# A change to a kernel

A Trainium2 kernel in raw Bass for eight cores. Each change is traced through the code before it is run; then its result is given, and at the end why.

## The inputs

From the reference program:

~~~python
kernel_name = 'mk_conv_seq_d1_conv_nchw512_6cd7ee'
_drawn_inputs = setup_inputs
def setup_inputs(seed: int = 0):
    np.random.seed(seed)
    _w = jnp.asarray
    def _rec_inputs():
        import jax
        import jax.numpy as jnp
        _gk = jax.random.key(seed)
        x = -9.26e-05 + 0.9999 * jax.random.normal(jax.random.fold_in(_gk, 1), (8, 512, 96, 96), jnp.float32)
        return x
    x = _rec_inputs()
    def _L0_conv_setup():
        import jax, jax.numpy as jnp
        import numpy as np
        C = 512
        CQK = C // 8
        key = jax.random.key(seed)
        ks = jax.random.split(key, 8)
        x = jax.random.normal(ks[0], (8, C, 96, 96), dtype=jnp.float32)
        wq = jax.random.normal(ks[1], (CQK, C), dtype=jnp.float32) * 0.02
        bq = jnp.zeros((CQK,), dtype=jnp.float32)
        wk = jax.random.normal(ks[2], (CQK, C), dtype=jnp.float32) * 0.02
        bk = jnp.zeros((CQK,), dtype=jnp.float32)
        wv = jax.random.normal(ks[3], (C, C), dtype=jnp.float32) * 0.02
        bv = jnp.zeros((C,), dtype=jnp.float32)
        gamma = jnp.ones((1,), dtype=jnp.float32) * 0.5
        return {'x': x, 'wq': wq, 'bq': bq, 'wk': wk, 'bk': bk, 'wv': wv, 'bv': bv, 'gamma': gamma}
    _L0_conv_all = _L0_conv_setup()
    _L0_conv_in = {k: v for k, v in _L0_conv_all.items() if k in ('wq', 'bq', 'wk', 'bk', 'wv', 'bv', 'gamma', )}
    del _L0_conv_all
    return {
        "x": x,
        "L0_conv_wq": _L0_conv_in["wq"],
        "L0_conv_bq": _L0_conv_in["bq"],
        "L0_conv_wk": _L0_conv_in["wk"],
        "L0_conv_bk": _L0_conv_in["bk"],
        "L0_conv_wv": _L0_conv_in["wv"],
        "L0_conv_bv": _L0_conv_in["bv"],
        "L0_conv_gamma": _L0_conv_in["gamma"],
    }
def setup_inputs(seed=0):
    import zlib
    import numpy as np
    out = dict(_drawn_inputs(seed))
    spreads = {'L0_conv_bq': (0.0, 0.299), 'L0_conv_bk': (0.0, 0.8), 'L0_conv_bv': (0.0, 0.1)}
    factors = {}
    for name, (base, spread) in spreads.items():
        noise = np.random.default_rng([zlib.crc32(name.encode()), seed]).standard_normal(out[name].shape)
        drawn = base * np.exp(spread * noise) if base else spread * noise
        out[name] = jnp.asarray(drawn.astype(out[name].dtype))
    for name, factor in factors.items():
        out[name] = (out[name] * factor).astype(out[name].dtype)
    return out
~~~

## The kernel

This version passes the check below.

~~~python
from contextlib import ExitStack
import concourse.bass as bass
from concourse import mybir
ALU = mybir.AluOpType
ACT = mybir.ActivationFunctionType
AX_X = mybir.AxisListType.X
F32 = mybir.dt.float32
F32R = mybir.dt.float32r
P = 128
def build(nc, x_cols, x_pix, x_grp, wqk_t, bqk, wv_t, bv, gamma, out):
    C, W, H = x_cols.shape
    CQK = wqk_t.shape[1] // 2
    KT = C // P
    L = H
    PIX = H * W
    LINES = 4
    UP = LINES * L
    COLS = W // LINES
    ROWS = H // LINES
    UNITS = COLS + ROWS
    KEPT = 4
    TURNED = 6
    AHEAD = 6
    EARLY = 3
    FIRST = 2
    BLOCK = 32
    HALF = P // 2
    SLOTS = 6
    TAIL = 4
    TERMS = 3
    ON_PE = range(W // 4 - 2, W // 4 + 2)
    assert H == W and 2 * CQK == P and C % P == 0 and W % LINES == 0 and UP <= 512 and LINES == KT == 4
    x_blocks = x_grp.rearrange("(k p) g w j -> p k (g w j)", p=P)
    x_col_blocks = x_cols.rearrange("(k p) w h -> p k (w h)", p=P)
    out_blocks = out.rearrange("(k p) g w j -> p k (g w j)", p=P)
    wv_tiles = wv_t.rearrange("(k p) c -> p k c", p=P)
    with ExitStack() as ctx:
        def sb(name, shape, dt=F32, stack=ctx):
            return stack.enter_context(nc.sbuf_tensor(name, shape, dt))
        def ps(name):
            return ctx.enter_context(nc.psum_tensor(name, [P, 512], F32))
        def sem(name):
            return ctx.enter_context(nc.semaphore(name))
        with ExitStack() as columns_only:
            wqk_hi = sb("wqk_hi", [P, KT, P], F32R, columns_only)
            x_hi = sb("x_hi", [P, KT, UP], F32R, columns_only)
            x_lo = sb("x_lo", [P, KT, UP], F32R, columns_only)
            arrivals = sb("arrivals", [P, KT * C], F32, columns_only)
            probs_turned_odd = sb("probs_turned_odd", [P, LINES, L], F32, columns_only)
            x_turned_more = sb("x_turned_more", [P, TURNED - KEPT, C], F32, columns_only)
            wqk_lo = sb("wqk_lo", [P, KT, P], F32R, columns_only)
        wv_hi = sb("wv_hi", [P, KT, C], F32R)
        wv_lo = sb("wv_lo", [P, KT, C], F32R)
        y_hi = sb("y_hi", [P, KT, UP], F32R)
        y_lo = sb("y_lo", [P, KT, UP], F32R)
        beyond_columns = sb("beyond_columns", [P, KT * C + UP + 2 * C - 2 * KT * UP])
        ident = beyond_columns[0:L, 0:L]
        wv_raw = arrivals[:, :].rearrange("p (k c) -> p k c", k=KT)
        y = sb("y", [P, KT, PIX])
        qk = sb("qk", [P, PIX])
        wqk_raw = y[:, 0, (EARLY + 1) * UP:(EARLY + 1) * UP + KT * P].rearrange("p (k c) -> p k c", k=KT)
        x_early = [None] + [y[:, :, t * UP:(t + 1) * UP] for t in range(1, EARLY + 1)]
        k_line = sb("k_line", [P, UP])
        qk_line = sb("qk_line", [P, UP])
        x_turned = sb("x_turned", [P, KEPT, C])
        probs = sb("probs", [L, LINES, L])
        probs_turned_even = sb("probs_turned_even", [P, LINES, L])
        small = sb("small", [P, 2 + 2 * KT + 3 * LINES])
        bqk_col = small[:, 0:1]
        gamma_col = small[:, 1:2]
        bv_col = small[:, 2:2 + KT]
        bias_col = small[:, 2 + KT:2 + 2 * KT]
        neg_max, row_sum, row_inv = [
            small[0:L, 2 + 2 * KT + LINES * n:2 + 2 * KT + LINES * (n + 1)] for n in range(3)]
        def chunk(t, k):
            return (t if t == 0 else t - EARLY) * KT + k
        def chunk_at(n):
            return (0 if n < KT else n // KT + EARLY), n % KT
        x_slots = ([arrivals[:, s * UP:(s + 1) * UP] for s in range(SLOTS - 1)] + [qk_line[:, :]]
                   + [qk[:, (COLS - TAIL + s) * UP:(COLS - TAIL + s + 1) * UP] for s in range(TAIL)])
        x_slot, chunk_before = [], []
        filled = [-1] * len(x_slots)
        for n in range((COLS - EARLY) * KT):
            free = range(len(x_slots)) if chunk_at(n)[0] <= COLS - TAIL else range(SLOTS)
            s = min(free, key=lambda s: filled[s])
            x_slot.append(s)
            chunk_before.append(filled[s])
            filled[s] = n
        v_ps = [ps("v_ps%d" % m) for m in range(KT)]
        y_ps = [ps("y_ps0"), ps("y_ps1"), ps("y_ps2")]
        score_banks = [ps("score_bank"), v_ps[1]]
        qk_ps = [bank[:, 0:UP] for bank in (v_ps[0], y_ps[2])]
        score_ps = [bank[0:L, 0:UP].rearrange("h (j g) -> h j g", j=LINES) for bank in score_banks]
        place = [u % 2 if u <= COLS else 0 for u in range(UNITS)]
        scores_of = [score_ps[n] for n in place]
        on_top = [1 if n and u < ON_PE[0] else 0 for u, n in enumerate(place)]
        pixel_rows = [[slice(0, L), slice(P - L, P)][n] for n in on_top]
        summed_rows = [[slice(0, L), slice(0, P)][n] for n in on_top]
        turned_of = [[probs_turned_even, probs_turned_odd][n] for n in place]
        def unit_before(u):
            return next((n for n in range(u - 1, -1, -1) if place[n] == place[u]), None)
        y_bank = [[y_ps[0], y_ps[1], v_ps[2], v_ps[3]][line % 4] if line < W else y_ps[line % 3]
                  for line in range(W + H)]
        def line_before(line):
            return next((n for n in range(line - 1, -1, -1) if y_bank[n] is y_bank[line]), None)
        def turned_slot(line):
            return line % TURNED if line < W + LINES else line % KEPT
        def turned_line_before(line):
            return next((n for n in range(line - 1, -1, -1) if turned_slot(n) == turned_slot(line)), None)
        def turned_fills(line):
            return sum(turned_slot(n) == turned_slot(line) for n in range(line + 1))
        def x_turned_of(line):
            slot = turned_slot(line)
            return x_turned[:, slot, :] if slot < KEPT else x_turned_more[:, slot - KEPT, :]
        def y_tile(line):
            return y_bank[line][:, 0:KT * L].rearrange("p (k g) -> p k g", k=KT)
        def y_by_group(line):
            return y_bank[line][:, 0:KT * L].rearrange("p (k g j) -> p k g j", k=KT, j=LINES)
        wqk_in, small_in = sem("wqk_in"), sem("small_in")
        wv_in = [sem("wv_in%d" % k) for k in range(KT)]
        x_arrived = [sem("x_arrived%d" % s) for s in range(SLOTS + TAIL)]
        x_early_in = [None] + [[sem("x_early_in%d_%d" % (t, k)) for k in range(KT)] for t in range(1, EARLY + 1)]
        turned_in = [sem("turned_in%d" % n) for n in range(TURNED)]
        rest_in = [sem("rest_in0"), sem("rest_in1")]
        out_stored = sem("out_stored")
        x_hi_used, proj_done = sem("x_hi_used"), sem("proj_done")
        scores_done, mix_done = sem("scores_done"), sem("mix_done")
        y_used, v_done = sem("y_used"), sem("v_done")
        wv_hi_done = sem("wv_hi_done")
        x_hi_done, qk_out, exp_done, row_staged, y_hi_done = (
            sem("x_hi_done"), sem("qk_out"), sem("exp_done"), sem("row_staged"), sem("y_hi_done"))
        wqk_hi_done, wqk_lo_done = sem("wqk_hi_done"), sem("wqk_lo_done")
        first_x_lo_done, bias_done = sem("first_x_lo_done"), sem("bias_done")
        pad_zeroed = sem("pad_zeroed")
        max_done, inv_done, probs_done, turn_done = (
            sem("max_done"), sem("inv_done"), sem("probs_done"), sem("turn_done"))
        ident_ones, ident_made, turned_in_bank = sem("ident_ones"), sem("ident_made"), sem("turned_in_bank")
        column_staged, out_done = sem("column_staged"), sem("out_done")
        odd_y_out, y_out = sem("odd_y_out"), sem("y_out")
        def y_taken(line):
            if line < W:
                return (odd_y_out if line % 2 else y_out), line // 2 + 1
            return y_out, W // 2 + line - W + 1
        wv_lo_done = sem("wv_lo_done")
        x_lo_done, y_lo_done = sem("x_lo_done"), sem("y_lo_done")
        def x_split(t, k):
            if t < FIRST:
                return first_x_lo_done, t * KT + k + 1
            return x_lo_done, (t - FIRST) * KT + k + 1
        def x_of(t, k):
            return x_early[t][:, k, :] if 1 <= t <= EARLY else x_slots[x_slot[chunk(t, k)]]
        def group(g):
            return slice(g * UP, (g + 1) * UP)
        def y_column(line):
            return y[:, :, :].rearrange("p k (g w j) -> p k g w j", w=W, j=LINES)[:, :, :, line, :]
        def y_row(row):
            return y[:, :, group(row // LINES)].rearrange("p k (w j) -> p k w j", j=LINES)[:, :, :, row % LINES]
        def by_rows(t, g):
            return t.rearrange("p (w h) -> p h w", h=H)[:, g * LINES:(g + 1) * LINES, :]
        block = ctx.enter_context(nc.Block())
        @block.sync
        def _(sp):
            def load_x(t, k):
                n = chunk(t, k)
                if chunk_before[n] >= 0:
                    sp.wait_ge(*x_split(*chunk_at(chunk_before[n])))
                sp.dma_start(x_slots[x_slot[n]], x_col_blocks[:, k, t * UP:(t + 1) * UP])\
                  .then_inc(x_arrived[x_slot[n]], 16)
            def load_early_x(t, k):
                sp.dma_start(x_early[t][:, k, :], x_col_blocks[:, k, t * UP:(t + 1) * UP])\
                  .then_inc(x_early_in[t][k], 16)
            def load_turned(line):
                if turned_line_before(line) is not None:
                    sp.wait_ge(mix_done, turned_line_before(line) + 1)
                pixels = x_pix[:, line, :] if line < W else x_pix[line - W, :, :]
                sp.dma_start(x_turned_of(line)[pixel_rows[line // LINES], :], pixels).then_inc(turned_in[turned_slot(line)], 16)
            def load_wv(k):
                sp.wait_ge(*x_split(COLS - 1, KT - 1))
                sp.dma_start(wv_raw[:, k, :], wv_tiles[:, k, :]).then_inc(wv_in[k], 16)
            def load_rest(g):
                sp.wait_ge(y_lo_done, (g + 1) * KT)
                sp.dma_start(y[:, :, group(g)], x_blocks[:, :, group(g)]).then_inc(rest_in[g % 2], 16)
            sp.dma_start(wqk_raw, wqk_t.rearrange("(k p) c -> p k c", p=P)).then_inc(wqk_in, 16)
            for k in range(KT):
                load_x(0, k)
            for k in range(KT - 1):
                load_early_x(1, k)
            sp.dma_start(bqk_col, bqk).then_inc(small_in, 16)
            sp.dma_start(bv_col, bv).then_inc(small_in, 16)
            sp.dma_start(gamma_col, gamma.to_broadcast([P, 1])).then_inc(small_in, 16)
            load_early_x(1, KT - 1)
            for k in range(KT):
                load_early_x(2, k)
            for n in range(LINES):
                load_early_x(3, n)
                load_turned(n)
            for n in range(LINES, TURNED):
                load_turned(n)
            for t in range(EARLY + 1, AHEAD):
                for k in range(KT):
                    load_x(t, k)
            for t in range(COLS):
                for j in range(LINES):
                    load_turned(t * LINES + j + TURNED)
                    if t + AHEAD < COLS - 2:
                        load_x(t + AHEAD, j)
                    elif COLS - 2 <= t + AHEAD - 1 < COLS:
                        load_x(t + AHEAD - 1, j)
                    if (COLS - 4) * LINES + 2 <= t * LINES + j < (COLS - 3) * LINES + 2:
                        load_wv(t * LINES + j - ((COLS - 4) * LINES + 2))
            for line in range(COLS * LINES + TURNED, (COLS + 2) * LINES):
                load_turned(line)
            for g in range(ROWS):
                if COLS + g + 2 < UNITS:
                    for j in range(LINES):
                        load_turned((COLS + g + 2) * LINES + j)
                if g == 0:
                    load_rest(0)
                for m in range(KT):
                    if m % 2 == 1 or g == ROWS - 1:
                        ms = slice(m, m + 1) if g == ROWS - 1 else slice(m - 1, m + 1)
                        sp.wait_ge(out_done, g * KT + m + 1)
                        sp.dma_start(out_blocks[:, ms, group(g)], y[:, ms, group(g)]).then_inc(out_stored, 16)
                if g < ROWS - 1:
                    load_rest(g + 1)
            sp.wait_ge(out_stored, 16 * (2 * (ROWS - 1) + KT))
        @block.tensor
        def _(pe):
            def project_hi(t, k):
                if t >= 2 and k == 0:
                    pe.wait_ge(qk_out, t - 1)
                for n, w in enumerate([wqk_hi, wqk_lo]):
                    if t == 0 and k == 0:
                        pe.wait_ge([wqk_hi_done, wqk_lo_done][n], 1)
                    if n == 0:
                        pe.wait_ge(x_hi_done, t * KT + k + 1)
                    mm = pe.matmul(qk_ps[t % 2], w[:, k, :], x_hi[:, k, :], start=(k == 0 and n == 0), stop=False)
                mm.then_inc(x_hi_used, 1)
            def project_lo(t, k):
                pe.wait_ge(*x_split(t, k))
                pe.matmul(qk_ps[t % 2], wqk_hi[:, k, :], x_lo[:, k, :], start=False, stop=(k == KT - 1))\
                  .then_inc(proj_done, 1)
            def project(t, ks=range(KT)):
                for k in ks:
                    project_hi(t, k)
                    project_lo(t, k)
            def scores(u):
                if u == 0:
                    pe.wait_ge(pad_zeroed, 1)
                if unit_before(u) is not None:
                    pe.wait_ge(turn_done if unit_before(u) in ON_PE else probs_done, unit_before(u) + 1)
                if u < COLS:
                    pe.wait_ge(column_staged, u + 1)
                else:
                    pe.wait_ge(row_staged, u - COLS + 1)
                for j in range(LINES):
                    line = slice(j * L, (j + 1) * L)
                    q_over_k = qk[:, (u * LINES + j) * L:(u * LINES + j + 1) * L] if u < COLS else qk_line[:, line]
                    mm = pe.matmul(scores_of[u][:, j, :], q_over_k, k_line[:, line], start=True, stop=True)
                mm.then_inc(scores_done, 1)
            def turn(u):
                if u == ON_PE[0]:
                    pe.wait_ge(ident_made, 1)
                pe.wait_ge(probs_done, u + 1)
                for j in range(LINES):
                    mm = pe.transpose(scores_of[u][:, j, :], probs[:, j, :], ident)
                mm.then_inc(turned_in_bank, 1)
            def mix(u, j):
                line = u * LINES + j
                rows = summed_rows[u]
                if u == 1 and j == 0:
                    pe.wait_ge(pad_zeroed, 3)
                if j == 0:
                    pe.wait_ge(turn_done, u + 1)
                pe.wait_ge(turned_in[turned_slot(line)], turned_fills(line) * 16)
                if line_before(line) is not None:
                    pe.wait_ge(*y_taken(line_before(line)))
                for k in range(KT):
                    for low in range(0, P, HALF):
                        mm = pe.matmul(y_tile(line)[low:low + HALF, k, :],
                                       x_turned_of(line)[rows, k * P + low:k * P + low + HALF],
                                       turned_of[u][rows, j, :], start=True, stop=True)
                mm.then_inc(mix_done, 1)
            def values(g, k, m):
                if g == 0 and m == 0:
                    pe.wait_ge(wv_hi_done, k + 1)
                    pe.wait_ge(wv_lo_done, k + 1)
                if k == 0 and g >= 1:
                    pe.wait_ge(out_done, (g - 1) * KT + m + 1)
                for n, (w, ys) in enumerate([(wv_hi, y_hi), (wv_lo, y_hi), (wv_hi, y_lo)]):
                    if m == 0 and n == 0:
                        pe.wait_ge(y_hi_done, g * KT + k + 1)
                    if m == 0 and n == TERMS - 1:
                        pe.wait_ge(y_lo_done, g * KT + k + 1)
                    mm = pe.matmul(v_ps[m][:, 0:UP], w[:, k, m * P:(m + 1) * P], ys[:, k, :],
                                   start=(k == 0 and n == 0), stop=(k == KT - 1 and n == TERMS - 1))
                if k == KT - 1:
                    mm.then_inc(v_done, 1)
                elif m == KT - 1:
                    mm.then_inc(y_used, 1)
            project(0)
            project(1, range(0, 2))
            scores(0)
            project(1, range(2, KT))
            project(2)
            for j in range(LINES):
                mix(0, j)
                if j == 0:
                    scores(1)
                else:
                    project(3, [j - 1])
            scores(2)
            project(3, [KT - 1])
            mix(1, 0)
            project(4, [0])
            mix(1, 1)
            project(4, range(1, KT))
            scores(3)
            mix(1, 2)
            mix(1, 3)
            for t in range(2, COLS):
                if t < COLS - 1:
                    scores(t + 2)
                if t + 3 < COLS:
                    for k in range(KT):
                        project_hi(t + 3, k)
                    for k in range(KT):
                        project_lo(t + 3, k)
                if t + 1 in ON_PE:
                    turn(t + 1)
                for j in range(LINES):
                    mix(t, j)
            scores(COLS + 1)
            for j in range(LINES):
                mix(COLS, j)
            turn(COLS + 1)
            for g in range(ROWS - 1):
                u = COLS + g + 1
                for k in range(KT):
                    for m in range(KT):
                        values(g, k, m)
                    if k == 0:
                        if u + 1 < UNITS:
                            scores(u + 1)
                        for j in range(LINES):
                            mix(u, j)
            for m in range(KT):
                for k in range(KT):
                    values(ROWS - 1, k, m)
        @block.scalar
        def _(act):
            def split_x(t, k):
                if 1 <= t <= EARLY:
                    act.wait_ge(x_early_in[t][k], 16)
                else:
                    n = chunk(t, k)
                    act.wait_ge(x_arrived[x_slot[n]], x_slot[:n + 1].count(x_slot[n]) * 16)
                if t >= 1:
                    act.wait_ge(x_hi_used, (t - 1) * KT + k + 1)
                    act.wait_ge(*x_split(t - 1, k))
                act.copy(x_hi[:, k, :], x_of(t, k)).then_inc(x_hi_done, 1)
            def take_qk(t):
                act.wait_ge(proj_done, (t + 1) * KT)
                act.activation(qk[:, t * UP:(t + 1) * UP], qk_ps[t % 2], ACT.Identity, bias=bqk_col).then_inc(qk_out, 1)
            def take_column(line):
                act.wait_ge(mix_done, line + 1)
                if line == 1:
                    act.wait_ge(*x_split(EARLY, KT - 1))
                act.copy(y_column(line), y_by_group(line)).then_inc(odd_y_out, 1)
            def split_wv(k):
                act.wait_ge(wv_in[k], 16)
                act.wait_ge(proj_done, COLS * KT)
                act.activation(wv_hi[:, k, :], wv_raw[:, k, :], ACT.Copy, scale=gamma_col).then_inc(wv_hi_done, 1)
            def stage_q(g):
                if g == 0:
                    act.wait_ge(*x_split(COLS - 1, KT - 1))
                    act.wait_ge(qk_out, COLS)
                else:
                    act.wait_ge(scores_done, COLS + g)
                act.copy(qk_line[:, :].rearrange("p (j w) -> p j w", w=W), by_rows(qk[:, :], g))
            def stage_k(g):
                act.wait_ge(scores_done, COLS + g)
                act.copy(k_line[0:CQK, :].rearrange("p (j w) -> p j w", w=W), by_rows(qk[CQK:P, :], g))\
                   .then_inc(row_staged, 1)
            def exps(u):
                act.wait_ge(max_done, u + 1)
                for j in range(LINES):
                    e = act.activation(scores_of[u][:, j, :], scores_of[u][:, j, :], ACT.Exp, bias=neg_max[:, j:j + 1],
                                       accum_out=row_sum[:, j:j + 1])
                e.then_inc(exp_done, 1)
                if u != COLS + 1 and COLS <= u < UNITS - 1:
                    stage_q(u + 1 - COLS)
                    stage_k(u + 1 - COLS)
            def split_y(g, k):
                act.wait_ge(*y_taken(W + (g + 1) * LINES - 1))
                if g >= 1 and k < KT - 1:
                    act.wait_ge(y_used, (g - 1) * (KT - 1) + k + 1)
                elif g >= 1:
                    act.wait_ge(v_done, g * KT)
                else:
                    act.wait_ge(wv_lo_done, min(k + 2, KT))
                act.copy(y_hi[:, k, :], y[:, k, group(g)]).then_inc(y_hi_done, 1)
            for t in range(4):
                for k in range(KT):
                    if t == 1 and k == KT - 1:
                        act.wait_ge(small_in, 16 * 3)
                        take_qk(0)
                    split_x(t, k)
                    if t == 2 and k == 1:
                        exps(0)
                if t == 2:
                    take_qk(1)
                if t == 3:
                    take_qk(2)
                    exps(1)
            for t in range(COLS):
                if t == 0:
                    for k in range(KT):
                        split_x(t + 4, k)
                        if k == 1:
                            take_column(1)
                    take_qk(t + 3)
                    exps(t + 2)
                elif t == 1:
                    take_column(t * LINES - 1)
                    take_qk(t + 3)
                    split_x(t + 4, 0)
                    exps(t + 2)
                    take_column(t * LINES + 1)
                    for k in range(1, KT):
                        split_x(t + 4, k)
                else:
                    take_column(t * LINES - 1)
                    if t == COLS - 3:
                        stage_k(0)
                    if t < COLS - 1:
                        exps(t + 2)
                    if t + 3 < COLS:
                        take_qk(t + 3)
                    if t == COLS - 4:
                        stage_q(0)
                    if t + 4 < COLS:
                        split_x(t + 4, 0)
                    take_column(t * LINES + 1)
                    for k in range(1, KT):
                        if t + 4 < COLS:
                            split_x(t + 4, k)
                if t == COLS - 2:
                    split_wv(0)
                    split_wv(1)
            take_column(W - 1)
            exps(COLS + 1)
            split_y(0, 0)
            stage_q(2)
            stage_k(2)
            split_wv(2)
            split_y(0, 1)
            split_wv(3)
            split_y(0, 2)
            split_y(0, 3)
            for g in range(ROWS):
                u = COLS + g + 1
                if u + 1 < UNITS:
                    exps(u + 1)
                for k in range(KT):
                    if g + 1 < ROWS:
                        split_y(g + 1, k)
        @block.vector
        def _(dve):
            def split_x(t, k):
                dve.wait_ge(x_hi_done, t * KT + k + 1)
                if t >= 1:
                    dve.wait_ge(proj_done, (t - 1) * KT + k + 1)
                dve.tensor_tensor(x_lo[:, k, :], x_of(t, k), x_hi[:, k, :].bitcast(F32), ALU.subtract)\
                    .then_inc(first_x_lo_done, 1)
            def stage_column(t):
                dve.wait_ge(qk_out, t + 1)
                if t >= 1:
                    dve.wait_ge(scores_done, t)
                dve.tensor_copy(k_line[0:CQK, :], qk[CQK:P, t * UP:(t + 1) * UP]).then_inc(column_staged, 1)
            def row_max(u):
                dve.wait_ge(scores_done, u + 1)
                dve.tensor_reduce(neg_max, scores_of[u], AX_X, ALU.max, negate=True).then_inc(max_done, 1)
            def divide(u):
                dve.wait_ge(exp_done, u + 1)
                dve.reciprocal(row_inv, row_sum).then_inc(inv_done, 1)
                dve.wait_ge(inv_done, u + 1)
                if u >= 1:
                    dve.wait_ge(turn_done, u)
                dve.tensor_tensor(probs[:, :, :], scores_of[u],
                                  row_inv.rearrange("h (j o) -> h j o", o=1).to_broadcast([L, LINES, L]),
                                  ALU.mult).then_inc(probs_done, 1)
            def turn(u):
                if unit_before(u) is not None:
                    dve.wait_ge(mix_done, (unit_before(u) + 1) * LINES)
                if u in ON_PE:
                    dve.wait_ge(turned_in_bank, u - ON_PE[0] + 1)
                    dve.tensor_copy(turned_of[u][0:L, :, :], scores_of[u]).then_inc(turn_done, 1)
                    return
                dve.wait_ge(probs_done, u + 1)
                for a in range(0, L, BLOCK):
                    for b in range(0, L, BLOCK):
                        to = pixel_rows[u].start + b
                        d = dve.transpose(turned_of[u][to:to + BLOCK, :, a:a + BLOCK],
                                          probs[a:a + BLOCK, :, b:b + BLOCK])
                d.then_inc(turn_done, 1)
            def take_column(line):
                dve.wait_ge(mix_done, line + 1)
                if line == 0:
                    dve.wait_ge(*x_split(EARLY, KT - 1))
                dve.tensor_copy(y_column(line), y_by_group(line)).then_inc(y_out, 1)
            def split_wv(k):
                dve.wait_ge(wv_hi_done, k + 1)
                if k == KT - 1:
                    dve.wait_ge(wv_lo_done, 1)
                dve.scalar_tensor_tensor(out=wv_lo[:, k, :], in0=wv_raw[:, k, :], scalar=gamma_col,
                                         in1=wv_hi[:, k, :].bitcast(F32), op0=ALU.mult, op1=ALU.subtract)\
                   .then_inc(wv_lo_done, 1)
            def add_row(line):
                if line == W:
                    dve.wait_ge(*y_taken(W - 2))
                    dve.wait_ge(*y_taken(W - 1))
                dve.wait_ge(mix_done, line + 1)
                row = y_row(line - W)
                dve.tensor_tensor(row, y_tile(line), row, ALU.add).then_inc(y_out, 1)
            def take_output(g, m):
                if m == 0:
                    dve.wait_ge(rest_in[g % 2], (g // 2 + 1) * 16)
                dve.wait_ge(v_done, g * KT + m + 1)
                rest = y[:, m, group(g)]
                dve.scalar_tensor_tensor(out=rest, in0=v_ps[m][:, 0:UP], scalar=bias_col[:, m:m + 1], in1=rest,
                                         op0=ALU.add, op1=ALU.add).then_inc(out_done, 1)
            dve.wait_ge(wqk_in, 16)
            dve.tensor_copy(wqk_hi[:, :, :], wqk_raw).then_inc(wqk_hi_done, 1)
            dve.wait_ge(wqk_hi_done, 1)
            dve.tensor_tensor(wqk_lo[:, :, :], wqk_raw, wqk_hi[:, :, :].bitcast(F32), ALU.subtract)\
                .then_inc(wqk_lo_done, 1)
            for t in range(FIRST):
                for k in range(KT):
                    if t == 1 and k == KT - 1:
                        stage_column(0)
                    split_x(t, k)
            row_max(0)
            dve.wait_ge(small_in, 16 * 3)
            dve.tensor_scalar(bias_col, bv_col, gamma_col, 2.0, ALU.mult, ALU.mult).then_inc(bias_done, 1)
            divide(0)
            turn(0)
            stage_column(1)
            row_max(1)
            stage_column(2)
            divide(1)
            for t in range(COLS):
                if t >= 2:
                    take_column(t * LINES - 2)
                    if t < COLS - 1:
                        row_max(t + 2)
                turn(t + 1)
                if t == 0:
                    take_column(0)
                if t == 0:
                    row_max(t + 2)
                if t < 2:
                    stage_column(t + 3)
                if t == 1:
                    row_max(t + 2)
                if t == COLS - 1:
                    split_wv(0)
                take_column(t * LINES if t >= 1 else 2)
                if t == COLS - 1:
                    split_wv(1)
                if 2 <= t < COLS - 3:
                    stage_column(t + 3)
                if t < COLS - 1:
                    divide(t + 2)
            take_column(W - 2)
            row_max(COLS + 1)
            for j in range(LINES):
                add_row(W + j)
            divide(COLS + 1)
            turn(COLS + 1)
            split_wv(2)
            split_wv(3)
            dve.wait_ge(bias_done, 1)
            for g in range(ROWS):
                u = COLS + g + 1
                if u + 1 < UNITS:
                    row_max(u + 1)
                if u < UNITS:
                    for j in range(LINES):
                        add_row(u * LINES + j)
                if u + 1 < UNITS:
                    divide(u + 1)
                    turn(u + 1)
                for m in range(KT):
                    take_output(g, m)
        @block.gpsimd
        def _(pool):
            def split_x(t, k):
                pool.wait_ge(x_hi_done, t * KT + k + 1)
                pool.wait_ge(proj_done, (t - 1) * KT + k + 1)
                pool.tensor_tensor(x_lo[:, k, :], x_of(t, k), x_hi[:, k, :].bitcast(F32), ALU.subtract)\
                    .then_inc(x_lo_done, 1)
            def split_y(g, k):
                pool.wait_ge(y_hi_done, g * KT + k + 1)
                if g == 0 and k == 0:
                    pool.wait_ge(mix_done, (COLS + 1) * LINES)
                pool.tensor_tensor(y_lo[:, k, :], y[:, k, group(g)], y_hi[:, k, :].bitcast(F32), ALU.subtract)\
                    .then_inc(y_lo_done, 1)
            pool.memset(k_line[CQK:P, :], 0.0).then_inc(pad_zeroed, 1)
            pool.memset(probs_turned_odd[0:P - L, :, :], 0.0).then_inc(pad_zeroed, 1)
            pool.memset(x_turned_more[0:P - L, :, :], 0.0).then_inc(pad_zeroed, 1)
            pool.wait_ge(pad_zeroed, 3)
            for t in range(FIRST, COLS):
                for k in range(KT):
                    split_x(t, k)
            pool.wait_ge(proj_done, COLS * KT)
            pool.memset(ident, 1.0).then_inc(ident_ones, 1)
            pool.wait_ge(ident_ones, 1)
            pool.affine_select(ident, ident, [[-1, L]], ALU.is_equal, 0.0, base=0, channel_multiplier=1)\
                .then_inc(ident_made, 1)
            for g in range(ROWS):
                for k in range(KT):
                    split_y(g, k)
def kernel(x, L0_conv_wq, L0_conv_bq, L0_conv_wk, L0_conv_bk, L0_conv_wv, L0_conv_bv, L0_conv_gamma):
    import numpy as np
    import concourse.bacc as bacc
    from concourse.bass_utils import run_bass_kernel_spmd
    x = np.ascontiguousarray(x)
    cores, C = x.shape[0], x.shape[1]
    H, W = x.shape[2], x.shape[3]
    by_group = x.reshape(cores, C, H // 4, 4, W).transpose(0, 1, 2, 4, 3)
    images = [{"x_cols": np.ascontiguousarray(x[b].transpose(0, 2, 1)),
               "x_pix": np.ascontiguousarray(x[b].transpose(1, 2, 0)),
               "x_grp": np.ascontiguousarray(by_group[b])} for b in range(cores)]
    shared = {
        "wqk_t": np.ascontiguousarray(np.concatenate([L0_conv_wq, L0_conv_wk]).T),
        "bqk": np.concatenate([L0_conv_bq, L0_conv_bk]).reshape(P, 1),
        "wv_t": np.ascontiguousarray(np.asarray(L0_conv_wv).T),
        "bv": np.ascontiguousarray(np.asarray(L0_conv_bv).reshape(C // P, P).T),
        "gamma": np.asarray(L0_conv_gamma).reshape(1, 1),
    }
    nc = bacc.Bacc("TRN2", target_bir_lowering=False, num_devices=cores, dynamic_dma_scratch_size=64)
    args = [nc.dram_tensor(n, a.shape, mybir.dt.from_np(a.dtype), kind="ExternalInput").ap()
            for n, a in {**images[0], **shared}.items()]
    out = nc.dram_tensor("out", by_group.shape[1:], F32, kind="ExternalOutput").ap()
    build(nc, *args, out)
    r = run_bass_kernel_spmd(nc, [{**image, **shared} for image in images], core_ids=list(range(cores)))
    outs = np.stack([r.results[b]["out"] for b in range(cores)])
    return np.ascontiguousarray(outs.transpose(0, 1, 2, 4, 3).reshape(x.shape))
~~~

## The check

Each version is built for the chip and then run in the instruction-level simulator with its race detector on. The run must end, and the outputs must be finite and agree with the reference within bounds. A version can fail by a data race, a semaphore race, a deadlock, NaN or inf, wrong values, a read of memory that it has not written, or a refusal by the build. The simulator fills memory that was never written with NaN and refuses most reads of bytes that still belong to an earlier tile.

## Change 1, to the kernel above

~~~diff
--- before.py
+++ after.py
@@ -21,6 +21,8 @@
     KEPT = 4
     TURNED = 6
     AHEAD = 6
+    LAST = 3
+    LAST_FROM = W - 10
     EARLY = 3
     FIRST = 2
     BLOCK = 32
@@ -43,19 +45,21 @@
             return ctx.enter_context(nc.semaphore(name))
         with ExitStack() as columns_only:
             wqk_hi = sb("wqk_hi", [P, KT, P], F32R, columns_only)
+            wqk_lo = sb("wqk_lo", [P, KT, P], F32R, columns_only)
             x_hi = sb("x_hi", [P, KT, UP], F32R, columns_only)
             x_lo = sb("x_lo", [P, KT, UP], F32R, columns_only)
+            x_turned_more = sb("x_turned_more", [P, TURNED - KEPT, C], F32, columns_only)
+            probs_turned_odd = sb("probs_turned_odd", [P, LINES, L], F32, columns_only)
             arrivals = sb("arrivals", [P, KT * C], F32, columns_only)
-            probs_turned_odd = sb("probs_turned_odd", [P, LINES, L], F32, columns_only)
-            x_turned_more = sb("x_turned_more", [P, TURNED - KEPT, C], F32, columns_only)
-            wqk_lo = sb("wqk_lo", [P, KT, P], F32R, columns_only)
         wv_hi = sb("wv_hi", [P, KT, C], F32R)
+        with ExitStack() as wv_only:
+            wv_raw = sb("wv_raw", [P, KT, C], F32, wv_only)
         wv_lo = sb("wv_lo", [P, KT, C], F32R)
         y_hi = sb("y_hi", [P, KT, UP], F32R)
         y_lo = sb("y_lo", [P, KT, UP], F32R)
         beyond_columns = sb("beyond_columns", [P, KT * C + UP + 2 * C - 2 * KT * UP])
-        ident = beyond_columns[0:L, 0:L]
-        wv_raw = arrivals[:, :].rearrange("p (k c) -> p k c", k=KT)
+        ident = beyond_columns[0:L, 2 * P:2 * P + L]
+        x_turned_last = arrivals[:, :].rearrange("p (n c) -> p n c", c=C)
         y = sb("y", [P, KT, PIX])
         qk = sb("qk", [P, PIX])
         wqk_raw = y[:, 0, (EARLY + 1) * UP:(EARLY + 1) * UP + KT * P].rearrange("p (k c) -> p k c", k=KT)
@@ -81,11 +85,20 @@
         x_slot, chunk_before = [], []
         filled = [-1] * len(x_slots)
         for n in range((COLS - EARLY) * KT):
-            free = range(len(x_slots)) if chunk_at(n)[0] <= COLS - TAIL else range(SLOTS)
+            t = chunk_at(n)[0]
+            free = ([3, 4, 5, 9] if t == COLS - 1 else [0, 1, 2, 8] if t == COLS - 2 else
+                    [s for s in range(len(x_slots)) if s < SLOTS or t <= COLS - TAIL + s - SLOTS])
             s = min(free, key=lambda s: filled[s])
             x_slot.append(s)
             chunk_before.append(filled[s])
             filled[s] = n
+        turned_slots, slot_line = [], [-1] * (TURNED + LAST)
+        for line in range(W + H):
+            free = (range(KEPT) if line >= W + LINES else
+                    range(TURNED + LAST) if line >= LAST_FROM else range(TURNED))
+            s = min(free, key=lambda s: slot_line[s])
+            turned_slots.append(s)
+            slot_line[s] = line
         v_ps = [ps("v_ps%d" % m) for m in range(KT)]
         y_ps = [ps("y_ps0"), ps("y_ps1"), ps("y_ps2")]
         score_banks = [ps("score_bank"), v_ps[1]]
@@ -104,14 +117,19 @@
         def line_before(line):
             return next((n for n in range(line - 1, -1, -1) if y_bank[n] is y_bank[line]), None)
         def turned_slot(line):
-            return line % TURNED if line < W + LINES else line % KEPT
+            return turned_slots[line]
         def turned_line_before(line):
             return next((n for n in range(line - 1, -1, -1) if turned_slot(n) == turned_slot(line)), None)
         def turned_fills(line):
             return sum(turned_slot(n) == turned_slot(line) for n in range(line + 1))
         def x_turned_of(line):
             slot = turned_slot(line)
+            if slot >= TURNED:
+                return x_turned_last[:, slot - TURNED, :]
             return x_turned[:, slot, :] if slot < KEPT else x_turned_more[:, slot - KEPT, :]
+        def last_chunk_under(slot):
+            low = (slot - TURNED) * C
+            return max(filled[s] for s in range(SLOTS - 1) if s * UP < low + C and (s + 1) * UP > low)
         def y_tile(line):
             return y_bank[line][:, 0:KT * L].rearrange("p (k g) -> p k g", k=KT)
         def y_by_group(line):
@@ -120,7 +138,7 @@
         wv_in = [sem("wv_in%d" % k) for k in range(KT)]
         x_arrived = [sem("x_arrived%d" % s) for s in range(SLOTS + TAIL)]
         x_early_in = [None] + [[sem("x_early_in%d_%d" % (t, k)) for k in range(KT)] for t in range(1, EARLY + 1)]
-        turned_in = [sem("turned_in%d" % n) for n in range(TURNED)]
+        turned_in = [sem("turned_in%d" % n) for n in range(TURNED + LAST)]
         rest_in = [sem("rest_in0"), sem("rest_in1")]
         out_stored = sem("out_stored")
         x_hi_used, proj_done = sem("x_hi_used"), sem("proj_done")
@@ -172,10 +190,12 @@
             def load_turned(line):
                 if turned_line_before(line) is not None:
                     sp.wait_ge(mix_done, turned_line_before(line) + 1)
+                elif turned_slot(line) >= TURNED:
+                    sp.wait_ge(*x_split(*chunk_at(last_chunk_under(turned_slot(line)))))
                 pixels = x_pix[:, line, :] if line < W else x_pix[line - W, :, :]
                 sp.dma_start(x_turned_of(line)[pixel_rows[line // LINES], :], pixels).then_inc(turned_in[turned_slot(line)], 16)
             def load_wv(k):
-                sp.wait_ge(*x_split(COLS - 1, KT - 1))
+                sp.wait_ge(proj_done, COLS * KT)
                 sp.dma_start(wv_raw[:, k, :], wv_tiles[:, k, :]).then_inc(wv_in[k], 16)
             def load_rest(g):
                 sp.wait_ge(y_lo_done, (g + 1) * KT)
@@ -199,17 +219,21 @@
             for t in range(EARLY + 1, AHEAD):
                 for k in range(KT):
                     load_x(t, k)
-            for t in range(COLS):
+            for t in range((LAST_FROM - TURNED) // LINES):
                 for j in range(LINES):
                     load_turned(t * LINES + j + TURNED)
                     if t + AHEAD < COLS - 2:
                         load_x(t + AHEAD, j)
                     elif COLS - 2 <= t + AHEAD - 1 < COLS:
                         load_x(t + AHEAD - 1, j)
-                    if (COLS - 4) * LINES + 2 <= t * LINES + j < (COLS - 3) * LINES + 2:
-                        load_wv(t * LINES + j - ((COLS - 4) * LINES + 2))
-            for line in range(COLS * LINES + TURNED, (COLS + 2) * LINES):
+            for line in range(LAST_FROM, (COLS + 2) * LINES):
                 load_turned(line)
+                if line == LAST_FROM + LAST - 1:
+                    load_wv(0)
+                    load_wv(1)
+                elif line == W - 1:
+                    load_wv(2)
+                    load_wv(3)
             for g in range(ROWS):
                 if COLS + g + 2 < UNITS:
                     for j in range(LINES):
@@ -397,8 +421,6 @@
                     act.wait_ge(y_used, (g - 1) * (KT - 1) + k + 1)
                 elif g >= 1:
                     act.wait_ge(v_done, g * KT)
-                else:
-                    act.wait_ge(wv_lo_done, min(k + 2, KT))
                 act.copy(y_hi[:, k, :], y[:, k, group(g)]).then_inc(y_hi_done, 1)
             for t in range(4):
                 for k in range(KT):
@@ -511,8 +533,6 @@
                 dve.tensor_copy(y_column(line), y_by_group(line)).then_inc(y_out, 1)
             def split_wv(k):
                 dve.wait_ge(wv_hi_done, k + 1)
-                if k == KT - 1:
-                    dve.wait_ge(wv_lo_done, 1)
                 dve.scalar_tensor_tensor(out=wv_lo[:, k, :], in0=wv_raw[:, k, :], scalar=gamma_col,
                                          in1=wv_hi[:, k, :].bitcast(F32), op0=ALU.mult, op1=ALU.subtract)\
                    .then_inc(wv_lo_done, 1)
~~~

### Trace

1. The diff, hunk by hunk.
- `LAST = 3` and `LAST_FROM = W - 10` = 86 are new.
- `columns_only` is reordered. `wv_raw` becomes its own scoped tensor that closes before `wv_lo`. `ident` moves to columns 256..351 of `beyond_columns`. `x_turned_last` is a view of `arrivals`.
- The `x_slot` free lists change for late t, and `turned_slots` is computed by an oldest-first rule.
- `x_turned_of` and `turned_slot` gain slots 6..8, and `last_chunk_under` is new. `turned_in` grows to 9 semaphores.
- `load_turned` gains a wait on `x_split`. `load_wv` waits on `proj_done`.
- The SP loop is cut at t=19, and a line loop 86..103 follows, with `load_wv` inside it.
- `split_y` and DVE `split_wv` each lose a `wv_lo_done` wait.

2. Layout, in floats per partition (UP=384, C=512, KT=4).
- Columns phase: wqk_hi 0..512, wqk_lo ..1024, x_hi ..2560, x_lo ..4096, x_turned_more ..5120, probs_turned_odd ..5504, arrivals ..7552.
- Overlay: wv_hi 0..2048, wv_raw 2048..4096, wv_lo the same 2048..4096, y_hi 4096..5632, y_lo 5632..7168, beyond 384 floats to 7552.
- Both sum to 7552, as before, so space does not grow. `ident` is at 7424..7520, inside its 384 columns.

3. Is `wv_raw` loaded over live bytes? It covers the end of x_hi and all of x_lo. `sp.wait_ge(proj_done, COLS * KT)` waits for 96, the count of `project_lo` on all 24 groups. `project_hi` of a group precedes its `project_lo` on PE, and the Trainium skill's tensor page has matmuls complete in program order. Pool's read of x_hi comes before `x_lo_done`, on which `project_lo` waits. Every reader is finished.

4. wv_hi covers wqk_hi, wqk_lo and x_hi up to 2048. `act.wait_ge(proj_done, COLS * KT)` still stands in `split_wv`, which covers all three.

5. wv_lo lies exactly on wv_raw. Does block k of wv_lo destroy another block's raw? No: `wv_lo[:, k, :]` and `wv_raw[:, k, :]` share the same 512 floats. ScalarE has read raw k before `wv_hi_done` k+1, on which DVE waits. The DVE instruction reads and writes the same element addresses in place with two SBUF inputs; the vector page gives the split-half order only to single-source 2-port modes. The removed `wv_lo_done, 1` wait guarded the old skewed overlap (old wv_lo block 3 over raw block 0), which no longer exists.

6. y_hi now covers x_turned_more, probs_turned_odd and arrivals 0..128. The removed `wv_lo_done, min(k + 2, KT)` protected raw weights in arrivals, but y_hi begins at 4096, where wv_raw ends. What remains is `y_taken(99)`: y_out at 48+4=52, from `add_row(99)`, which waits for `mix_done` 100. Lines up to 99 are the only ones in slots 4..8, and unit 23 (lines 92..95) is the last on probs_turned_odd. Reads are finished.

7. y_lo covers arrivals 128..1664. Pool's `mix_done, (COLS + 1) * LINES` = 100 covers x_turned_last. The last x chunks there were read by ScalarE and Pool before their projections, hence before that mix on PE.

8. `ident` is at arrivals 1920..2016. The x slots end at 5*384=1920 and x_turned_last uses 0..1536, so these bytes belong to nobody else; y_lo stops at arrivals 1664. Pool writes it after proj_done 96, met at PE t=20 in `project_lo(23)`, before `turn(22)` at t=21. The wait can be met.

9. x slots. For t=22 the list is [0,1,2,8], for t=23 [3,4,5,9]; oldest-first gives four distinct slots each. Slot 6+i is qk group 20+i and holds x of t ≤ 20+i. `take_qk(22)` overwrites slot 8 only after proj_done 92, so x of 22 is used; likewise slot 9 at 96. Slot 5 (qk_line) is overwritten by `stage_q(0)` after `x_split(23, 3)`. Slots 6 and 7 last hold t ≤ 20 and t ≤ 21, freed before `take_qk(20)` and `take_qk(21)`.

10. Turned slots. Lines 0..85 run cyclically as line % 6. At 86 slots 6, 7, 8 are empty: 86→6, 87→7, 88→8. Then 89→2 (80), 90→3, 91→4, 92→5, 93→0, 94→1, 95→6 (86), 96→7, 97→8, 98→2 (89), 99→3 (90). From 100 only 0..3: 100→0 (93), 101→1 (94), 102→2 (98), 103→3 (99), then cyclic. Each refill waits on `mix_done` of the previous line, so each semaphore has one DMA in flight.

11. First fill of slots 6..8. Slot 6 (0..512) lies over x slots 0 and 1, slot 7 over 1 and 2, slot 8 (1024..1536) over 2 and 3. `last_chunk_under` takes the largest final chunk: t=22 for slots 6 and 7, t=23 for slot 8 through x slot 3. `x_lo_done` comes from Pool alone in chunk order, so the largest covers the others; ScalarE's read precedes it through x_hi_done. No x load into 0..3 follows.

12. Unit 21 (lines 84..87) has on_top=1: pixels go to rows 32..127 but all 128 rows are summed. Rows 0..31 of slots 6 and 7 are never zeroed by a memset. Do they hold NaN? They hold x chunks, DMAed over all 128 partitions across 0..1024, finite values. probs_turned_odd rows 0..31 stay zero, since `turn` of u<22 writes from row 32 on. The products are 0. `turn(23)` on DVE writes rows 0..95 only after mix_done 88, the end of unit 21. Units 22 and up sum rows 0..95, which the DMA fills. The stale rows are written and ordered through SP's wait and `turned_in`.

13. Coverage on SP: t=0..19 loads lines 6..85; x 6..21 at t=0..15, 22 at t=17, 23 at t=18. Lines 86..103 follow, then 104 on in the g loop. Nothing is skipped.

14. Deadlock? Loading x 22 at SP t=17 waits at most for x 21, split by ScalarE at its t=17, needing mixes up to line 69; lines up to 74 are issued. x 23 uses slots that x 22 avoids. Line 88 waits for x 23's split, at ScalarE t=19, which needs mix 77; loaded. `load_wv(0)` waits for proj_done 96 at PE t=20, before mix 80; lines up to 79 are loaded. Line 89 then waits for mix 80, loaded. ScalarE reaches `split_wv(0)` at t=22, after column 89. Line 95 needs mix 86, loaded, so `load_wv(2)` follows. Line 103 needs mix 99, loaded. Lines 104..107 need mixes 100..103, which follow `values(0,0,m)`; those need wv blocks 0 and y block 0, none behind SP any further. DVE `split_wv(2)` waits for ScalarE's, which follows `split_y(0,0)` and waits on `add_row(99)`, earlier on DVE. No cycle.

15. The riskiest access is the sum over stale rows 0..31 of slots 6 and 7; the full-partition x DMAs and the zeroed rows of `probs_turned_odd` close it. The next is line 88's DMA over x slots 2 and 3, closed by the `x_split` wait in `load_turned`. No fault was found, so a pass is expected.

Verdict before the run: it passes the check (chance of passing: 90 in 100).

### Result

The version passed the check. It also gave the right result on a Trainium2 chip.

## Why change 1 passed

A near version failed with a data race:

~~~text
RaceCondition: Single-core race (core 0)
WRITE(beyond_columns) without proper synchronization with prior op WRITE(x_turned_more) that updates turned_in5 to 224, but this WRITE only waited on turned_in5 >= 208. The prior op is SDMA packets on HWDGE queue of SP (qSPDynamicHW) engines 0,1,2,3,4,5,6,7,8,9,10,11,12,13,14,15 (#183 on engine 0).
Prior Instruction I-387 :  SP DMACopy wait:S[mix_done]>=78 out=[dt.float32@x_turned_more_set+512:[[1024, 96], [1, 512]]] in=[dt.float32@x_pix_set+42496:[[49152, 96], [1, 512]]] queue=qSPDynamicHW mode=Copy oob_is_err=True cce_op=AluOpType.bypass single_packet=False ant_dge_precooked=True  update:S[turned_in5]+=16
[cut]
~~~

From that version to this one:

~~~diff
--- before.py
+++ after.py
@@ -22,5 +22,5 @@
     TURNED = 6
     AHEAD = 6
-    LAST = 4
+    LAST = 3
     LAST_FROM = W - 10
     EARLY = 3
@@ -49,7 +49,7 @@
             x_hi = sb("x_hi", [P, KT, UP], F32R, columns_only)
             x_lo = sb("x_lo", [P, KT, UP], F32R, columns_only)
+            x_turned_more = sb("x_turned_more", [P, TURNED - KEPT, C], F32, columns_only)
+            probs_turned_odd = sb("probs_turned_odd", [P, LINES, L], F32, columns_only)
             arrivals = sb("arrivals", [P, KT * C], F32, columns_only)
-            probs_turned_odd = sb("probs_turned_odd", [P, LINES, L], F32, columns_only)
-            x_turned_more = sb("x_turned_more", [P, TURNED - KEPT, C], F32, columns_only)
         wv_hi = sb("wv_hi", [P, KT, C], F32R)
         with ExitStack() as wv_only:
@@ -59,5 +59,5 @@
         y_lo = sb("y_lo", [P, KT, UP], F32R)
         beyond_columns = sb("beyond_columns", [P, KT * C + UP + 2 * C - 2 * KT * UP])
-        ident = beyond_columns[0:L, 0:L]
+        ident = beyond_columns[0:L, 2 * P:2 * P + L]
         x_turned_last = arrivals[:, :].rearrange("p (n c) -> p n c", c=C)
         y = sb("y", [P, KT, PIX])
~~~

The easiest place to break is `ident`: Pool writes it after only `pool.wait_ge(proj_done, COLS * KT)`, count 96, which PE reaches at t=20, before mix 80, while pixel loads are still arriving. Its bytes must therefore lie under nothing still being loaded.

Here `beyond_columns` is floats 7168..7552, inside `arrivals` (5504..7552), and `ident` takes `arrivals` 1920..2016. Past x slots 0..4 (end 1920) and past `x_turned_last`, which with `LAST = 3` ends at 1536.

The near version declared `x_turned_more` last, at 6528..7552, so slot 5 was 7040..7552 and `ident = beyond_columns[0:L, 0:L]` was 7168..7264, inside it. I-387 fits: offset +512 is slot 5, 42496 = 83·512 is line 83, 224 = 14·16 is its fourteenth fill. The other write is Pool's into `ident`, since nothing else writes `beyond_columns`; it was ordered only after fill 13 (208), line 77, mixed before t=20.

Moving `x_turned_more` to 4096..5120 removes the overlap. The column move alone would not: 7424..7520 is still slot 5. With `LAST = 4` in the new order, a fourth slot at 1536..2048 would cover `ident` (not run). The rule, that overlapping writes need an order, comes from the message; the overlap from the code.

The trace in hindsight. The forecast was right. Step 8 decides it: it places `ident` at `arrivals` 1920..2016, clear of x slots, `x_turned_last` and `y_lo`. The overlap that the near version had was with `x_turned_more`, which step 2 puts at 4096..5120, away from `ident`. Steps 2 and 11 supply the layout and slot bounds, which recount correctly.

Step 15 ranked stale rows 0..31 of slots 6 and 7 as riskiest, though the near run broke at `ident`; steps 2 and 8 had already closed that.

The pass settles, for the simulator, the doubts in steps 5 and 6 over the removed `wv_lo_done` waits, the stale rows in step 12 and the queue order in step 14. The chip run also gave the right result.

To carry over. When scoped buffers are reordered so that later tensors overlay them, compute each overlay's offsets and check that the wait before its first write covers every load still in flight into those bytes; in the near version the wait on projections did not cover line 83's pixel load, which PE had not waited for before those projections.
